# A change to a kernel

A Trainium2 kernel in Tile for eight cores. Each change is traced through the code before it is run; then its result is given, and at the end why.

## The inputs

From the reference program:

~~~python
kernel_name = 'mk_recurrent_d1_jaxref_r8_3ba1ff'
~~~

The reference program's inputs, by name, type and shape, before any split over the cores:

~~~text
L0_attn_hidden_states: bfloat16 [16, 256, 128]
L0_attn_w_dec_attn: bfloat16 [128, 128]
L0_attn_w_out: bfloat16 [128, 256]
L0_attn_b_out: bfloat16 [128]
L0_ffn_wqkv: bfloat16 [2, 128, 1536]
L0_ffn_q_scale: bfloat16 [2, 64]
L0_ffn_k_scale: bfloat16 [2, 64]
L0_ffn_wo: bfloat16 [2, 512, 128]
L0_ffn_ln_g: bfloat16 [2, 128]
L0_ffn_ln_b: bfloat16 [2, 128]
L0_ffn_w1: bfloat16 [2, 128, 682]
L0_ffn_b1: bfloat16 [2, 682]
L0_ffn_w2: bfloat16 [2, 341, 128]
L0_ffn_b2: bfloat16 [2, 128]
~~~

## The kernel

This version passes the check below. Parts that the changes do not touch are left out, as marked.

~~~python
from contextlib import ExitStack
import ml_dtypes
import numpy as np
from concourse import mybir
BF = mybir.dt.bfloat16
FH = mybir.dt.float16
F32 = mybir.dt.float32
AF = mybir.ActivationFunctionType
ALU = mybir.AluOpType
AX = mybir.AxisListType
ET = mybir.EngineType
EXPSET = "natural_log_exp_and_others"
GELUSET = "gelu_and_others"
NEG = -1e30
LNS = 2.0 ** 24
# ... lines 16 to 44 left out
    for col in range(256):
# ... lines 46 to 61 left out
        self.alts, self.deps, self.ps, self.tbl, self.release = alts, deps, ps, tbl, release
class Graph:
    def __init__(self):
        self.ops = []
    def op(self, eng, cost, fn, deps=(), ps=(), tbl=None, release=0.0, alts=()):
# ... lines 67 to 72 left out
        self.ops.append(o)
        return o
def build(E):
    G = Graph()
    op = G.op
    def PB():
        return Ps("big")
    def PM():
        return Ps("sm")
    def big(p):
        return E.big[p.slot]
# ... lines 84 to 143 stand in the diff
        tl = []
        for qk in range(2):
            tq = []
            for a in range(2):
                col = 4 * qk + 2 * l
# ... lines 149 to 164 stand in the diff
        for a in range(2):
            def f(l=l, a=a):
                E.POOL.tensor_copy(
                    out=E.wqp[l][:].rearrange("p (g a) (h d) -> p g a h d", a=2, h=4)[:, :, a],
                    in_=E.wq[l][:, 0:1024].rearrange("p (g h a d) -> p g a h d", g=4, h=4, a=2)[:, :, a],
                )
            def f2(l=l, a=a):
                E.DVE.tensor_copy(
                    out=E.wqp[l][:].rearrange("p (g a) (h d) -> p g a h d", a=2, h=4)[:, :, a],
                    in_=E.wq[l][:, 0:1024].rearrange("p (g h a d) -> p g a h d", g=4, h=4, a=2)[:, :, a],
                )
            pl.append(op("POOL", 0.55, f, release=(4.4 if l == 0 else 11.0), alts=[("DVE", 0.26, f2)]))
# ... lines 177 to 183 stand in the diff
        def f(l=l, p=p):
            for a in range(2):
                for c in range(3):
                    o = sm(p)[0:114, 3 * a + c : 3 * a + c + 1]
                    E.PE.matmul(o, lhsT=E.w1[l][:, a, 114 * c : 114 * c + 114], rhs=E.lnbb[:, l : l + 1],
                                start=True, stop=False, skip_group_check=True)
                    E.PE.matmul(o, lhsT=E.b1raw[:, l, a, 114 * c : 114 * c + 114], rhs=E.onesrow[:, 0:1],
                                start=False, stop=True, skip_group_check=True)
        t = op("PE", 1.3, f, [o_vt], [p], release=10.0 + 4 * l)
        def f(l=l, p=p):
            E.DVE.tensor_copy(out=E.b1c[:, l].rearrange("p a c -> p (a c)"), in_=sm(p)[0:114, 0:6])
        b1c_o.append(op("DVE", 0.08, f, [t], [p]))
    xT_o, xb_o = [], []
    for s in range(2):
        def f(s=s):
            for i in (2 * s, 2 * s + 1):
                E.POOL.tensor_scalar(
# ... lines 201 to 207 stand in the diff
                E.PE.transpose(sm(p)[:, 128 * u : 128 * u + 128], E.xn[:, 2 * s + u, :], E.eyef[:])
        t = op("PE", 0.43, f, [a], [p], release=10.0)
        def f(s=s, p=p):
            E.ACT.activation(
                out=E.xT[s][:].rearrange("p (t u) -> p u t", u=2),
                in_=sm(p)[:, 0:256].rearrange("p (u t) -> p u t", u=2), func=AF.Copy,
            )
        def f2(s=s, p=p):
            E.DVE.tensor_copy(
                out=E.xT[s][:].rearrange("p (t u) -> p u t", u=2),
# ... lines 218 to 220 left out
        def f(s=s):
            E.POOL.tensor_copy(out=E.xb[s][:], in_=E.xT[s][:])
        def f2(s=s):
            E.ACT.activation(out=E.xb[s][:], in_=E.xT[s][:], func=AF.Copy)
        xb_o.append(op("POOL", 0.4, f, [xT_o[s]], alts=[("ACT", 0.31, f2)]))
    def f():
        E.POOL.tensor_copy(out=E.wdf[:], in_=E.wdec[:])
        E.POOL.tensor_copy(out=E.woh[:], in_=E.wout[:])
    o_wd = op("POOL", 0.7, f, release=12.0)
    p = PM()
    def f(p=p):
        for k in range(2):
            E.PE.transpose(sm(p, FH)[:, 128 * k : 128 * k + 128], E.woh[:, 128 * k : 128 * k + 128], E.eye)
    t = op("PE", 0.22, f, [o_wd], [p])
    def f(p=p):
        E.DVE.tensor_copy(out=E.wT[:].rearrange("p a b -> p (a b)"), in_=sm(p, FH)[:, 0:256])
    o_wT = op("DVE", 0.2, f, [t], [p])
    sts_o = []
    for s in range(2):
        p = PM()
        def f(s=s, p=p):
            for u in range(2):
                E.PE.transpose(sm(p, FH)[:, 128 * u : 128 * u + 128], E.xb[s][:, 128 * u : 128 * u + 128], E.eye)
        t = op("PE", 0.22, f, [xb_o[s]], [p])
        def f(s=s, p=p):
            E.DVE.tensor_copy(out=E.xnat[s][:].rearrange("p a b -> p (a b)"), in_=sm(p, FH)[:, 0:256])
        def f2(s=s, p=p):
            E.ACT.activation(out=E.xnat[s][:].rearrange("p a b -> p (a b)"), in_=sm(p, FH)[:, 0:256], func=AF.Copy)
        o_xn = op("DVE", 0.2, f, [t], [p], alts=[("ACT", 0.264, f2)])
        p = PM()
        def f(s=s, p=p):
            E.PE.matmul(sm(p)[:, 0:256], lhsT=E.wdf[:], rhs=E.xT[s][:], start=True, stop=True)
        t = op("PE", 0.85, f, [xT_o[s], o_wd], [p])
        def f(s=s, p=p):
            E.ACT.activation(out=E.qf[s][:], in_=sm(p)[:, 0:256], func=AF.Copy)
        def f2(s=s, p=p):
            E.DVE.tensor_copy(out=E.qf[s][:], in_=sm(p)[:, 0:256])
        t = op("ACT", 0.264, f, [t], [p], alts=[("DVE", 0.33, f2)])
        p = PM()
        def f(s=s, p=p):
            x, qf, ps = E.xT[s], E.qf[s], sm(p)
            kw = dict(skip_group_check=True)
# ... lines 263 to 270 left out
            def f(s=s, p=p, u=u, sl=sl):
                E.DVE.tensor_reduce(out=E.nm[s][:, u : u + 1], in_=sm(p)[:, sl], axis=AX.X, op=ALU.max, negate=True)
            m = op("DVE", 0.2 + 0.13 * u, f, [t], [p])
            def f(s=s, p=p, u=u, sl=sl):
                E.ACT.activation(out=E.pr[s][:, sl], in_=sm(p)[:, sl], func=AF.Exp, bias=E.nm[s][:, u : u + 1],
                                 accum_out=E.nm[s][:, 2 + u : 3 + u])
# ... lines 277 to 285 left out
        def f(s=s, p=p):
            for k in range(3):
                E.PE.transpose(sm(p, FH)[:, 128 * k : 128 * k + 128], E.pr[s][:, 128 * k : 128 * k + 128], E.eye)
        t = op("PE", 0.32, f, [t], [p])
        def f(s=s, p=p):
            E.DVE.tensor_copy(out=E.prT[s][:], in_=sm(p, FH)[:, 0:384])
        def f2(s=s, p=p):
            E.ACT.activation(out=E.prT[s][:], in_=sm(p, FH)[:, 0:384], func=AF.Copy)
        t = op("DVE", 0.27, f, [t], [p], alts=[("ACT", 0.37, f2)])
        p = PM()
        def f(s=s, p=p):
            pc, prT, kw = sm(p), E.prT[s], dict(skip_group_check=True)
# ... lines 298 to 301 left out
        def f(s=s, p=p):
            E.ACT.activation(out=E.cT[s][:], in_=sm(p)[:, 0:256], func=AF.Copy)
        def f2(s=s, p=p):
            E.DVE.tensor_copy(out=E.cT[s][:], in_=sm(p)[:, 0:256])
        t = op("ACT", 0.264, f, [t], [p], alts=[("DVE", 0.33, f2)])
        p = PM()
        def f(s=s, p=p):
            kw = dict(skip_group_check=True)
            for u in range(2):
                o = sm(p)[:, 128 * u : 128 * u + 128]
                E.PE.matmul(o, lhsT=E.xb[s][:, u:256:2], rhs=E.wT[:, 0, :], start=True, stop=False, **kw)
                E.PE.matmul(o, lhsT=E.cT[s][:, u:256:2], rhs=E.wT[:, 1, :], start=False, stop=False, **kw)
                E.PE.matmul(o, lhsT=E.onesrow[:, 0:128], rhs=E.brow[:, 0, :], start=False, stop=True, **kw)
        t = op("PE", 0.64, f, [t, o_wT, xb_o[s]], [p])
        def f(s=s, p=p):
            E.DVE.tensor_copy(out=E.so[s][:], in_=sm(p)[:, 0:256])
        def f2(s=s, p=p):
            E.ACT.activation(out=E.so[s][:], in_=sm(p)[:, 0:256], func=AF.Copy)
        t = op("DVE", 0.33, f, [t], [p], alts=[("ACT", 0.264, f2)])
        def f(s=s):
            E.ACT.activation(out=E.sts[s][:], in_=E.so[s][:], func=AF.Tanh)
# ... lines 323 to 331 stand in the diff
                def f(s=s, l=l, i=i, p=p):
                    for g in range(2):
# ... lines 334 to 340 stand in the diff
                    E.ACT.activation(
                        out=E.qk[s][:, i].rearrange("p g a t -> p (g a t)"),
                        in_=big(p)[:].rearrange("p g t -> p (g t)"), func=AF.Copy,
                    )
                def f2(s=s, i=i, p=p):
                    E.DVE.tensor_copy(
                        out=E.qk[s][:, i].rearrange("p g a t -> p (g a t)"), in_=big(p)[:].rearrange("p g t -> p (g t)")
                    )
                ev.append(op("ACT", 0.904, f, [t], [p], alts=[("DVE", 1.13, f2)]))
# ... lines 350 to 354 left out
                def fe(eng, s=s, i=i):
# ... lines 356 to 363 left out
            for u in range(2):
                p = PM()
                def f(s=s, l=l, u=u, p=p):
                    E.PE.matmul(sm(p), lhsT=E.hsA[s][:, 128 * u : 128 * u + 128], rhs=E.wq[l][:, 1024:1536],
                                start=True, stop=True)
                t = op("PE", 0.43, f, hs_o, [p])
                def f(s=s, u=u, p=p):
                    E.ACT.activation(
                        out=E.val[s][:, u, :, 0:64], in_=sm(p).rearrange("p (h d) -> p h d", h=8), func=AF.Copy
                    )
                def f2(s=s, u=u, p=p):
# ... lines 375 to 379 left out
            for half in range(2):
                def fe(eng, s=s, half=half):
# ... lines 382 to 384 left out
                    else:
                        getattr(E, eng).tensor_copy(out=E.vsw[s][r], in_=E.val[s][r, 1 - half])
                o_vsw.append(op("POOL", 0.56, lambda fe=fe: fe("POOL"), [vo[1 - half]], alts=[
                    ("DVE", 0.21, lambda fe=fe: fe("DVE")), ("ACT", 0.53, lambda fe=fe: fe("ACT"))]))
            p = PM()
            def f(s=s, p=p):
                for g in range(4):
                    for a in range(2):
                        E.PE.matmul(
                            sm(p)[32 * g : 32 * g + 32, 0:256], lhsT=E.B("blk"), rhs=E.sq[s][:, g, a, :],
                            start=(a == 0), stop=(a == 1), skip_group_check=True,
                        )
# ... lines 397 to 405 stand in the diff
            def f(s=s, p=p):
                for g in range(4):
                    E.PE.matmul(
                        big(p)[:, g // 2, 256 * (g % 2) : 256 * (g % 2) + 256],
                        lhsT=E.H("selr", 128 * g, 128 * g + 128), rhs=E.rb[s][:], start=True, stop=True,
                        skip_group_check=True,
                    )
            t = op("PE", 0.85, f, [t], [p])
            def f(s=s, p=p):
                E.ACT.activation(
                    out=E.rbc[s][:].rearrange("p g t -> p (g t)"), in_=big(p)[:].rearrange("p g t -> p (g t)"),
                    func=AF.Copy,
                )
            def f2(s=s, p=p):
                E.DVE.tensor_copy(
                    out=E.rbc[s][:].rearrange("p g t -> p (g t)"), in_=big(p)[:].rearrange("p g t -> p (g t)")
                )
            o_rbc = op("ACT", 0.904, f, [t], [p], alts=[("DVE", 1.13, f2)])
            mul = []
            for i in range(2):
                def f(s=s, l=l, i=i):
                    c_ = E.ctab[l][:, i].unsqueeze(1).broadcast_to([128, 2, 2, 256])
                    E.DVE.tensor_tensor(out=E.t1[s][:, i], in0=E.qk[s][:, i], in1=c_, op=ALU.mult)
                def f2(s=s, l=l, i=i):
                    c_ = E.ctab[l][:, i].unsqueeze(1).broadcast_to([128, 2, 2, 256])
                    E.POOL.tensor_tensor(out=E.t1[s][:, i], in0=E.qk[s][:, i], in1=c_, op=ALU.mult)
                a = op("DVE", 0.602, f, [ev[i], tabs[l][i][0], tabs[l][i][2]], alts=[("POOL", 2.13, f2)])
                def f(s=s, l=l, i=i):
                    s_ = E.stab[l][:, i].unsqueeze(1).broadcast_to([128, 2, 2, 256])
                    E.DVE.tensor_tensor(out=E.t2[s][:, i], in0=E.qk[s][:, i][:, :, ::-1, :], in1=s_, op=ALU.mult)
                def f2(s=s, l=l, i=i):
                    s_ = E.stab[l][:, i].unsqueeze(1).broadcast_to([128, 2, 2, 256])
                    E.POOL.tensor_tensor(out=E.t2[s][:, i], in0=E.qk[s][:, i][:, :, ::-1, :], in1=s_, op=ALU.mult)
                b = op("DVE", 0.602, f, [ev[i], tabs[l][i][1], tabs[l][i][3]], alts=[("POOL", 2.13, f2)])
                def f(s=s, i=i):
                    E.DVE.tensor_tensor(out=E.t1[s][:, i], in0=E.t1[s][:, i], in1=E.t2[s][:, i], op=ALU.add)
                def f2(s=s, i=i):
                    E.POOL.tensor_tensor(out=E.t1[s][:, i], in0=E.t1[s][:, i], in1=E.t2[s][:, i], op=ALU.add)
# ... lines 444 to 458 left out
            t0 = op("PE", 1.7, f, [o_rbc], pp)
# ... lines 460 to 490 left out
            for u in range(2):
                p = PB()
                def f(s=s, u=u, p=p):
                    pT, val, vsw, pb = E.pT[s], E.val[s], E.vsw[s], big(p)
                    kw = dict(start=True, stop=True, skip_group_check=True)
# ... lines 496 to 508 left out
                def f(s=s, l=l, u=u, p=p):
# ... lines 510 to 512 left out
                    E.DVE.tensor_tensor(
                        out=E.on[s][:, u].rearrange("p (x h d) -> p x h d", x=2, h=4), in0=ov[:, :, :, 0:64],
                        in1=rec.unsqueeze(3).broadcast_to([128, 2, 4, 64]), op=ALU.mult,
                    )
                t = op("DVE", 0.85, f, [t], [p])
                def f(s=s, u=u, p=pt):
                    pov = sm(p, FH).rearrange("p (c t) -> p c t", c=4)
                    for c in range(4):
                        E.PE.transpose(pov[:, c, 128 * u : 128 * u + 128], E.on[s][:, u, 128 * c : 128 * c + 128], E.eye)
                to.append(op("PE", 0.43, f, [t], [pt]))
            def f(s=s, p=pt):
                E.ACT.activation(out=E.oT[s][:].rearrange("p c t -> p (c t)"), in_=sm(p, FH), func=AF.Copy)
            def f2(s=s, p=pt):
                E.DVE.tensor_copy(out=E.oT[s][:].rearrange("p c t -> p (c t)"), in_=sm(p, FH))
# ... lines 527 to 554 stand in the diff
            def f(s=s, p=p):
                E.PE.matmul(sm(p)[:, 256:512], lhsT=E.B("avg"), rhs=E.s2[s][:], start=True, stop=True, skip_group_check=True)
            t = op("PE", 0.22, f, [t], [p])
            def f(s=s, p=p):
                E.ACT.activation(out=E.rst[s][:], in_=sm(p)[:, 256:512], func=AF.Ln, bias=E.epsv[:, 0:1])
                E.ACT.activation(out=E.rst[s][:], in_=E.rst[s][:], func=AF.Exp, scale=-0.5)
            t = op("ACT", 0.82, f, [t], [p], tbl="E")
            def f(s=s, p=p):
                E.DVE.tensor_tensor(out=E.hn[s][:], in0=sm(p)[:, 0:256], in1=E.rst[s][:], op=ALU.mult)
# ... lines 564 to 572 left out
            hgo = []
            for c in range(3):
                def f(s=s, l=l, c=c, p=pg):
                    pbf = big(p)[:].rearrange("p b t -> p (b t)")
                    E.ACT.activation(out=E.gl[s][:, c], in_=pbf[0:114, 256 * c : 256 * c + 256], func=AF.Gelu,
                                     bias=E.b1c[:, l, 1, c : c + 1])
                t = op("ACT", 0.358, f, [tg, b1c_o[l]], [pg], tbl="G")
                def f(s=s, l=l, c=c, p=pa):
                    pbf = big(p)[:].rearrange("p b t -> p (b t)")
                    E.DVE.scalar_tensor_tensor(
                        out=E.hg[s][:, c], in0=pbf[0:114, 256 * c : 256 * c + 256], scalar=E.b1c[:, l, 0, c : c + 1],
                        in1=E.gl[s][:, c], op0=ALU.add, op1=ALU.mult,
                    )
                hgo.append(op("DVE", 0.396, f, [t, ta, b1c_o[l]], [pa]))
# ... lines 587 to 623 stand in the diff
                        for c in range(3):
                            E.PE.matmul(o, lhsT=E.hg[s][:, c, u:256:2], rhs=E.w2[1][:, c, :], start=False,
                                        stop=(c == 2), skip_group_check=True)
                t = op("PE", 0.64, f, hgo + [t0], [p])
                def f(s=s, p=p):
                    E.ACT.activation(out=E.th[s][:], in_=sm(p)[:, 0:256], func=AF.Tanh, scale=0.5)
                a = op("ACT", 0.264, f, [t], [p], tbl="G")
                def f(s=s, p=p):
                    E.DVE.scalar_tensor_tensor(out=E.gu[s][:], in0=sm(p)[:, 0:256], scalar=0.5, in1=E.sts[s][:],
                                               op0=ALU.mult, op1=ALU.mult)
                b = op("DVE", 0.335, f, [t, sts_o[s]], [p])
                def f(s=s):
                    E.DVE.tensor_tensor(out=E.gw[s][:], in0=E.gu[s][:], in1=E.xtok[:, s, :], op=ALU.add)
                c = op("DVE", 0.2, f, [b])
                def f(s=s):
                    E.DVE.tensor_tensor(out=E.gu[s][:], in0=E.gu[s][:], in1=E.th[s][:], op=ALU.mult)
                    E.DVE.tensor_tensor(out=E.mine[s][:], in0=E.gu[s][:], in1=E.gw[s][:], op=ALU.add)
                t = op("DVE", 0.5, f, [a, c])
                fin.append(op("POOL", 0.1, lambda s=s: E.send(s), [t]))
# ... lines 643 to 685 stand in the diff
    ACT, DVE, POOL, PE, SP = nc.scalar, nc.vector, nc.gpsimd, nc.tensor, nc.sync
    hid = ins["L0_attn_hidden_states"]
    wdec_d, wout_d, bout_d = ins["L0_attn_w_dec_attn"], ins["L0_attn_w_out"], ins["L0_attn_b_out"]
    wqkv_d, qs_d, ks_d = ins["L0_ffn_wqkv"], ins["L0_ffn_q_scale"], ins["L0_ffn_k_scale"]
    wo_d, lng_d, lnb_d = ins["L0_ffn_wo"], ins["L0_ffn_ln_g"], ins["L0_ffn_ln_b"]
    w1_d, b1_d, w2_d, b2_d = ins["L0_ffn_w1"], ins["L0_ffn_b1"], ins["L0_ffn_w2"], ins["L0_ffn_b2"]
# ... lines 692 to 699 left out
    offh, nh, ch_d = pack(["eye", "cen", "selr"], np.float16, "chc")
    offb, nb, cb_d = pack(["blk", "avg", "decm", "mm"], ml_dtypes.bfloat16, "cbc")
    rope_d = nc.inline_tensor(cc["rope"].astype(np.float16), name="ropec")
    eyef_d = nc.inline_tensor(cc["eye"].astype(np.float32), name="eyefc")
# ... lines 704 to 709 stand in the diff
        for p in o.ps:
            p.slot = PSLOT[p.id]
    with ExitStack() as es:
# ... lines 713 to 717 left out
        def T(shape, dt, name):
            t = cst.tile(shape, dt, name=name)
            setattr(E, name, t)
            return t
        def T2(shape, dt, name):
            ts = [cst.tile(shape, dt, name=f"{name}{s}") for s in range(2)]
            setattr(E, name, ts)
            return ts
        E.big = [psp.tile([128, 2, 512], F32, name=f"big{i}") for i in range(SLOTS["big"])]
        E.sm = [psp.tile([128, 512], F32, name=f"sm{i}") for i in range(SLOTS["sm"])]
# ... lines 728 to 736 left out
        T([128, 4, 256], FH, "rope")
        SP.dma_start(out=E.rope[:], in_=rope_d[:, :].rearrange("p (a t) -> p a t", a=4))
        T([8, 32], BF, "qraw")
        T([6, 128], BF, "lrow")
        T([1, 2, 2, 342], BF, "b1raw")
        T([1, 2, 128], BF, "brow")
        T2([128, 4, 128], BF, "wo")
        T2([128, 2, 342], BF, "w1")
        T2([114, 3, 128], BF, "w2")
        T([128, 128], BF, "wdec")
        T([128, 256], BF, "wout")
# ... lines 748 to 766 stand in the diff
            DVE.memset(E.w2[l][96:114, 2, :], 0.0)
        DVE.memset(E.onesrow[:], 1.0)
        for s in range(2):
            DVE.memset(E.hsA[s][64:128, 0:1], 0.0)
            DVE.memset(E.hsF[s][64:128, 0:1], 0.0)
            DVE.memset(E.val[s][:, :, :, 64:65], 1.0)
        POOL.dma_start(out=E.b1raw[:, :, :, 0:341], in_=b1_d.rearrange("(o l) (a f) -> o l a f", o=1, a=2))
        POOL.dma_start(out=E.brow[:, 0, :], in_=bout_d.rearrange("(o d) -> o d", o=1))
        POOL.dma_start(out=E.brow[:, 1, :], in_=b2_d[1:2, :])
        for l in range(2):
            if l == 1:
                SP.dma_start(out=E.wq[1][:], in_=wqkv_d[1])
            SP.dma_start(out=E.wo[l][:], in_=wo_d[l].rearrange("(c p) d -> p c d", p=128))
            SP.dma_start(out=E.w1[l][:, :, 0:341], in_=w1_d[l].rearrange("d (a f) -> d a f", a=2))
            SP.dma_start(out=E.w2[l][:, 0:2, :], in_=w2_d[l, 0:228].rearrange("(c p) d -> p c d", p=114))
            SP.dma_start(out=E.w2[l][0:113, 2, :], in_=w2_d[l, 228:341])
            if l == 0:
                SP.dma_start(out=E.eyef[:], in_=eyef_d[:, :])
                SP.dma_start(out=E.wdec[:], in_=wdec_d[:, :])
                SP.dma_start(out=E.wout[:], in_=wout_d[:, :])
        def H(k, a=0, b=None):
            lo, hi = offh[k]
            return ch[:, lo + a : (hi if b is None else lo + b)]
# ... lines 790 to 792 left out
        E.H, E.B, E.eye = H, B, H("eye")
        E.xt4 = E.xtok[:].rearrange("p s (u d) -> p (s u) d", u=2)
        T([128, 4, 6], F32, "stt")
        T([128, 4, 2], F32, "mv")
        T([128, 4], F32, "rs0")
# ... lines 798 to 804 stand in the diff
        T2([128, 2, 2, 256], FH, "stab")
        T2([128, 2, 342], FH, "w1g")
        T2([128, 8, 128], BF, "wqp")
        T([128, 128], F32, "wdf")
        T([128, 256], FH, "woh")
        T([128, 2, 128], FH, "wT")
        T([128, 4, 16], F32, "recs")
        for nm, shape, dt in (
            ("xT", [128, 256], F32), ("xb", [128, 256], FH), ("xnat", [128, 2, 128], FH), ("qf", [128, 256], F32),
            ("nm", [128, 4], F32), ("pr", [128, 384], FH), ("rc", [128, 2], F32), ("prT", [128, 384], FH),
            ("cT", [128, 256], FH), ("so", [128, 256], F32), ("sts", [128, 256], FH),
# ... lines 816 to 823 stand in the diff
            T2(shape, dt, nm)
        ov = out.rearrange("(r s) (p u) d -> p s r (u d)", r=8, u=2)
        box = {}
        def send(s):
            if not box:
                col = tc.collective(
                    replica_groups=[list(range(8))], shared_outs=[e[:] for e in E.every], sems=2
                )
                box["cm"], box["col"], box["n"] = col, col.__enter__(), []
            col = box["col"]
            col.remote_dma_broadcast_einops(
                E.every[s][:], E.mine[s][:], remote_sem=col.sems[s], repeat="R p f -> S p R f"
            )
            box["n"].append(s)
            if len(box["n"]) == 2:
                for k in box["n"]:
                    col.wait_inc(col.sems[k], 16, acquire=[E.every[k][:]])
                    SP.dma_start(out=ov[:, k], in_=E.every[k][:])
                box["cm"].__exit__(None, None, None)
        def warm(n, kind, slot):
# ... lines 844 to 846 left out
        E.send = send
# ... lines 848 to 857 left out
~~~

## The check

Each version is built for the chip and then run in the instruction-level simulator with its race detector on. The run must end, and the outputs must be finite and agree with the reference within bounds. A version can fail by a data race, a semaphore race, a deadlock, NaN or inf, wrong values, a read of memory that it has not written, or a refusal by the build. The simulator fills memory that was never written with NaN and refuses most reads of bytes that still belong to an earlier tile. Tile gives a tile its slot at its first write; tiles of one tag take their slots in the order in which the code first writes them, while other ready work may be reordered; a deadlock over slots is found when the kernel is built. The race detector takes semaphore waits and drains, with what follows from them, as order. Queue order serves between TensorE's matmuls and transposes, except in the row-tile case below; on another engine it does not order a compute instruction's write after an earlier compute instruction's read, whatever the distance. It also counts as data races, when nothing orders them, two engines on one PSUM bank and 32-partition quadrant, reads included; two matmuls from different row tiles of one tiling mode into one bank and quadrant; and two Pool instructions in which different Q7 cores both read or both write the same 16 partitions, the cores being counted from each operand's start partition. A wait on an engine's compute instruction covers its earlier compute instructions. Most reads of SBUF or PSUM bytes last written under another tensor's name are refused, padding included.

## Change 1, to the kernel above

~~~diff
--- before.py
+++ after.py
@@ -84,60 +84,69 @@
     def sm(p, dt=F32):
         t = E.sm[p.slot]
         return t[:] if dt == F32 else t[:].bitcast(dt)
-    def f():
-        for i in range(4):
-            E.DVE.bn_stats(out=E.stt[:, i, :], in_=E.xt4[:, i, :])
-        for i in range(4):
-            E.DVE.bn_aggr(out=E.mv[:, i, :], in_=E.stt[:, i, :])
-    o_bn = op("DVE", 1.15, f, release=2.3)
-    def f():
-        E.ACT.activation(out=E.rs0[:], in_=E.mv[:, :, 1], func=AF.Ln, bias=E.epsv[:, 0:1])
-        E.ACT.activation(out=E.rs0[:], in_=E.rs0[:], func=AF.Exp, scale=-0.5)
-    o_rs = op("ACT", 0.45, f, [o_bn], tbl="E")
-    xh_o, hs0 = [], []
+    def res(o, hs, up, first):
+        r = slice(64 * up, 64 * up + 64)
+        E.PE.matmul(o[r, 0:256], lhsT=E.eye[r, r], rhs=hs[r, up : 256 + up], start=first, stop=bool(up),
+                    skip_group_check=True)
+    xh_o, hs0, o_rs = [], [], []
     for s in range(2):
+        def f(s=s):
+            for i in (2 * s, 2 * s + 1):
+                E.DVE.bn_stats(out=E.stt[:, i, :], in_=E.xt4[:, i, :])
+            for i in (2 * s, 2 * s + 1):
+                E.DVE.bn_aggr(out=E.mv[:, i, :], in_=E.stt[:, i, :])
+        t = op("DVE", 0.56, f, release=2.3)
+        def f(s=s):
+            r = E.rs0[:, 2 * s : 2 * s + 2]
+            E.ACT.activation(out=r, in_=E.mv[:, 2 * s : 2 * s + 2, 1], func=AF.Ln, bias=E.epsv[:, 0:1])
+            E.ACT.activation(out=r, in_=r, func=AF.Exp, scale=-0.5)
+        o_rs.append(op("ACT", 0.45, f, [t], tbl="E"))
         def f(s=s):
             for i in (2 * s, 2 * s + 1):
                 E.DVE.tensor_scalar(
                     out=E.xh[:, i, :], in0=E.xt4[:, i, :], scalar1=E.mv[:, i, 0:1], scalar2=E.rs0[:, i : i + 1],
                     op0=ALU.subtract, op1=ALU.mult,
                 )
-        xh_o.append(op("DVE", 0.45, f, [o_rs]))
+        xh_o.append(op("DVE", 0.45, f, [o_rs[s]]))
         p = PM()
         def f(s=s, p=p):
             for u in range(2):
                 E.PE.transpose(sm(p, FH)[:, 128 * u : 128 * u + 128], E.xh[:, 2 * s + u, :], E.eye)
         t = op("PE", 0.22, f, [xh_o[s]], [p])
-        def f(s=s, p=p):
-            pv = sm(p, FH)[:, 0:256].rearrange("p (u t) -> p t u", u=2)
-            E.DVE.tensor_copy(out=E.hsA[s][0:64, :].rearrange("p (t u) -> p t u", u=2), in_=pv[0:64])
-        def f2(s=s, p=p):
-            pv = sm(p, FH)[:, 0:256].rearrange("p (u t) -> p t u", u=2)
-            E.ACT.activation(out=E.hsA[s][0:64, :].rearrange("p (t u) -> p t u", u=2), in_=pv[0:64], func=AF.Copy)
-        a = op("DVE", 0.33, f, [t], [p], alts=[("ACT", 0.27, f2)])
-        def f(s=s, p=p):
-            pv = sm(p, FH)[:, 0:256].rearrange("p (u t) -> p t u", u=2)
-            E.ACT.activation(out=E.hsA[s][64:128, 1:256:2], in_=pv[64:128, :, 0], func=AF.Copy)
-            E.ACT.activation(out=E.hsA[s][64:128, 2:256:2], in_=pv[64:128, 0:127, 1], func=AF.Copy)
-        def f2(s=s, p=p):
-            pv = sm(p, FH)[:, 0:256].rearrange("p (u t) -> p t u", u=2)
-            E.DVE.tensor_copy(out=E.hsA[s][64:128, 1:256:2], in_=pv[64:128, :, 0])
-            E.DVE.tensor_copy(out=E.hsA[s][64:128, 2:256:2], in_=pv[64:128, 0:127, 1])
-        b = op("ACT", 0.32, f, [t], [p], alts=[("DVE", 0.4, f2)])
-        hs0.append([a, b])
+        def fe(eng, up, s=s, p=p):
+            if up:
+                o = E.hsA[s][64:128, 1:257].rearrange("p (t u) -> p t u", u=2)
+            else:
+                o = E.hsA[s][0:64, 0:256].rearrange("p (t u) -> p t u", u=2)
+            i_ = sm(p, FH)[64 * up : 64 * up + 64, 0:256].rearrange("p (u t) -> p t u", u=2)
+            if eng == "ACT":
+                E.ACT.activation(out=o, in_=i_, func=AF.Copy)
+            else:
+                E.DVE.tensor_copy(out=o, in_=i_)
+        hs0.append([
+            op("DVE", 0.33, lambda fe=fe, up=up: fe("DVE", up), [t], [p], alts=[
+                ("ACT", 0.27, lambda fe=fe, up=up: fe("ACT", up))])
+            for up in range(2)
+        ])
     def f():
         E.DVE.tensor_copy(
             out=E.qrep[:].rearrange("p (h d) -> p h d", h=4), in_=E.qraw[:].unsqueeze(1).broadcast_to([8, 4, 32])
         )
-    o_qr = op("DVE", 0.1, f, release=6.5)
+    o_qr = op("DVE", 0.1, f, release=4.6)
     p = PM()
     def f(p=p):
         E.PE.matmul(sm(p)[:, 0:8], lhsT=E.qrep[:], rhs=E.eye[0:8, 0:8], start=True, stop=True, skip_group_check=True)
-        E.PE.matmul(sm(p)[:, 8:14], lhsT=E.lrow[:], rhs=E.eye[0:6, 0:6], start=True, stop=True, skip_group_check=True)
     t = op("PE", 0.1, f, [o_qr], [p])
     def f(p=p):
-        E.DVE.tensor_copy(out=E.vt[:, 0:14], in_=sm(p)[:, 0:14])
-        E.DVE.tensor_copy(out=E.lnbb[:], in_=E.vt[:, 10:12])
+        E.DVE.tensor_copy(out=E.vtq[:], in_=sm(p)[:, 0:8])
+    o_vtq = op("DVE", 0.08, f, [t], [p])
+    p = PM()
+    def f(p=p):
+        E.PE.matmul(sm(p)[:, 0:6], lhsT=E.lrow[:], rhs=E.eye[0:6, 0:6], start=True, stop=True, skip_group_check=True)
+    t = op("PE", 0.1, f, [], [p], release=7.0)
+    def f(p=p):
+        E.DVE.tensor_copy(out=E.vtl[:], in_=sm(p)[:, 0:6])
+        E.DVE.tensor_copy(out=E.lnbb[:], in_=E.vtl[:, 2:4])
     o_vt = op("DVE", 0.2, f, [t], [p])
     tabs, perm, w1g_o, b1c_o = [], [], [], []
     for l in range(2):
@@ -149,16 +158,16 @@
                 def f(l=l, qk=qk, a=a, col=col):
                     E.DVE.tensor_scalar(
                         out=E.ctab[l][:, qk, a, :], in0=E.rope[:, 2 * qk, :],
-                        scalar1=E.vt[:, col + a : col + a + 1], scalar2=None, op0=ALU.mult,
-                    )
-                tq.append(op("DVE", 0.196, f, [o_vt], release=5.5))
+                        scalar1=E.vtq[:, col + a : col + a + 1], scalar2=None, op0=ALU.mult,
+                    )
+                tq.append(op("DVE", 0.196, f, [o_vtq], release=5.5))
                 def f(l=l, qk=qk, a=a, col=col):
                     E.DVE.tensor_scalar(
                         out=E.stab[l][:, qk, a, :], in0=E.rope[:, 2 * qk + 1, :],
-                        scalar1=E.vt[:, col + 1 - a : col + 2 - a], scalar2=(-1.0 if a == 0 else 1.0),
+                        scalar1=E.vtq[:, col + 1 - a : col + 2 - a], scalar2=(-1.0 if a == 0 else 1.0),
                         op0=ALU.mult, op1=ALU.mult,
                     )
-                tq.append(op("DVE", 0.196, f, [o_vt], release=5.5))
+                tq.append(op("DVE", 0.196, f, [o_vtq], release=5.5))
             tl.append(tq)
         tabs.append(tl)
         pl = []
@@ -177,7 +186,7 @@
         perm.append(pl)
         def f(l=l):
             E.DVE.tensor_scalar(
-                out=E.w1g[l][:], in0=E.w1[l][:], scalar1=E.vt[:, 8 + l : 9 + l], scalar2=None, op0=ALU.mult
+                out=E.w1g[l][:], in0=E.w1[l][:], scalar1=E.vtl[:, l : l + 1], scalar2=None, op0=ALU.mult
             )
         w1g_o.append(op("DVE", 0.31, f, [o_vt], release=10.0 + 4 * l))
         p = PM()
@@ -201,7 +210,7 @@
                     out=E.xn[:, i, :], in0=E.xt4[:, i, :], scalar1=E.mv[:, i, 0:1], scalar2=E.rs0[:, i : i + 1],
                     op0=ALU.subtract, op1=ALU.mult,
                 )
-        a = op("POOL", 0.8, f, [o_rs])
+        a = op("POOL", 1.53, f, [o_rs[s]])
         p = PM()
         def f(s=s, p=p):
             for u in range(2):
@@ -323,9 +332,8 @@
         sts_o.append(op("ACT", 0.31, f, [t], tbl="G"))
     fin = []
     for s in range(2):
-        x_o, hs_o = xT_o[s], hs0[s]
+        hs_o = hs0[s]
         for l in range(2):
-            xin = "xT" if l == 0 else "x2"
             ev, sqo = [], []
             for i in range(2):
                 p = PB()
@@ -334,7 +342,7 @@
                         for a in range(2):
                             E.PE.matmul(
                                 big(p)[:, g, 256 * a : 256 * a + 256], lhsT=E.wqp[l][:, 2 * (2 * i + g) + a, :],
-                                rhs=E.hsA[s][:], start=(a == 0), stop=(a == 1), skip_group_check=True,
+                                rhs=E.hsA[s][:, 0:256], start=(a == 0), stop=(a == 1), skip_group_check=True,
                             )
                 t = op("PE", 0.85, f, hs_o + perm[l], [p])
                 def f(s=s, i=i, p=p):
@@ -397,9 +405,15 @@
             t = op("PE", 0.5, f, sqo, [p])
             def f(s=s, p=p):
                 E.DVE.tensor_scalar(out=E.r[s][:], in0=sm(p)[:, 0:256], scalar1=1e-24, scalar2=None, op0=ALU.max)
-            t = op("DVE", 0.33, f, [t], [p])
-            def f(s=s):
-                E.ACT.activation(out=E.r[s][:], in_=E.r[s][:], func=AF.Ln, scale=LNS)
+            def f2(s=s, l=l, p=p):
+                E.ACT.activation(out=E.r[s][:], in_=sm(p)[:, 0:256], func=AF.Relu, bias=E.epsv[:, 2:3])
+                E.relu.add((s, l))
+            t = op("DVE", 0.33, f, [t], [p], alts=[("ACT", 0.36, f2)])
+            def f(s=s, l=l):
+                if (s, l) in E.relu:
+                    E.ACT.activation(out=E.r[s][:], in_=E.r[s][:], func=AF.Ln, scale=LNS, bias=E.epsv[:, 3:4])
+                else:
+                    E.ACT.activation(out=E.r[s][:], in_=E.r[s][:], func=AF.Ln, scale=LNS)
                 E.ACT.activation(out=E.rb[s][:], in_=E.r[s][:], func=AF.Exp, scale=-0.5, bias=E.epsv[:, 1:2])
             t = op("ACT", 0.85, f, [t], tbl="E")
             p = PB()
@@ -527,28 +541,28 @@
             t = op("ACT", 0.904, f, to, [pt], alts=[("DVE", 1.13, f2)])
             p = PM()
             def f(s=s, l=l, p=p):
+                res(sm(p), E.hsA[s], 0, True)
                 for c in range(4):
-                    E.PE.matmul(sm(p)[:, 0:256], lhsT=E.wo[l][:, c, :], rhs=E.oT[s][:, c, :], start=(c == 0), stop=(c == 3))
-            t = op("PE", 0.85, f, [t], [p])
-            def f(s=s, p=p, xin=xin):
-                E.DVE.tensor_tensor(out=E.x1[s][:], in0=sm(p)[:, 0:256], in1=getattr(E, xin)[s][:], op=ALU.add)
-            o_x1 = op("DVE", 0.335, f, [t, x_o], [p])
-            def fe(eng, up, s=s):
-                o = E.hsF[s][64:128, 1:256] if up else E.hsF[s][0:64, :]
-                i_ = E.x1[s][64:128, 0:255] if up else E.x1[s][0:64, :]
+                    E.PE.matmul(sm(p)[:, 0:256], lhsT=E.wo[l][:, c, :], rhs=E.oT[s][:, c, :], start=False,
+                                stop=False, skip_group_check=True)
+                res(sm(p), E.hsA[s], 1, False)
+            t = op("PE", 1.2, f, [t] + hs_o, [p])
+            def fe(eng, up, s=s, p=p):
+                o = E.hsF[s][64:128, 1:257] if up else E.hsF[s][0:64, 0:256]
+                i_ = sm(p)[64 * up : 64 * up + 64, 0:256]
                 if eng == "ACT":
                     E.ACT.activation(out=o, in_=i_, func=AF.Copy)
                 else:
-                    getattr(E, eng).tensor_copy(out=o, in_=i_)
-            a, b = [
-                op("DVE", 0.2, lambda fe=fe, up=up: fe("DVE", up), [o_x1], alts=[
-                    ("ACT", 0.307, lambda fe=fe, up=up: fe("ACT", up)), ("POOL", 0.4, lambda fe=fe, up=up: fe("POOL", up))])
+                    E.DVE.tensor_copy(out=o, in_=i_)
+            hf = [
+                op("DVE", 0.331, lambda fe=fe, up=up: fe("DVE", up), [t], [p], alts=[
+                    ("ACT", 0.264, lambda fe=fe, up=up: fe("ACT", up))])
                 for up in range(2)
             ]
             p = PM()
             def f(s=s, p=p):
-                E.PE.matmul(sm(p)[:, 0:256], lhsT=E.H("cen"), rhs=E.hsF[s][:], start=True, stop=True, skip_group_check=True)
-            t = op("PE", 0.22, f, [a, b], [p])
+                E.PE.matmul(sm(p)[:, 0:256], lhsT=E.H("cen"), rhs=E.hsF[s][:, 0:256], start=True, stop=True, skip_group_check=True)
+            t = op("PE", 0.22, f, hf, [p])
             def f(s=s, p=p):
                 E.ACT.activation(out=E.s2[s][:], in_=sm(p)[:, 0:256], func=AF.Square)
             t = op("ACT", 0.264, f, [t], [p])
@@ -587,37 +601,39 @@
             if l == 0:
                 p = PM()
                 def f(s=s, l=l, p=p):
+                    res(sm(p), E.hsF[s], 0, True)
                     for c in range(3):
-                        E.PE.matmul(sm(p)[:, 0:256], lhsT=E.w2[l][:, c, :], rhs=E.hg[s][:, c, :], start=(c == 0), stop=(c == 2))
-                t = op("PE", 0.64, f, hgo, [p])
-                def f(s=s, l=l, p=p):
-                    E.DVE.scalar_tensor_tensor(
-                        out=E.x2[s][:], in0=sm(p)[:, 0:256], scalar=E.vt[:, 12 + l : 13 + l], in1=E.x1[s][:],
-                        op0=ALU.add, op1=ALU.add,
-                    )
-                x_o = op("DVE", 0.396, f, [t], [p])
-                def fe(eng, up, s=s):
-                    o = E.hsA[s][64:128, 1:256] if up else E.hsA[s][0:64, :]
-                    i_ = E.x2[s][64:128, 0:255] if up else E.x2[s][0:64, :]
+                        E.PE.matmul(sm(p)[:, 0:256], lhsT=E.w2[l][:, c, :], rhs=E.hg[s][:, c, :], start=False,
+                                    stop=False, skip_group_check=True)
+                    res(sm(p), E.hsF[s], 1, False)
+                t = op("PE", 1.0, f, hgo, [p])
+                def fe(eng, up, s=s, l=l, p=p):
+                    o = E.hsA[s][64:128, 1:257] if up else E.hsA[s][0:64, 0:256]
+                    i_ = sm(p)[64 * up : 64 * up + 64, 0:256]
+                    b = E.vtl[64 * up : 64 * up + 64, 4 + l : 5 + l]
                     if eng == "ACT":
-                        E.ACT.activation(out=o, in_=i_, func=AF.Copy)
+                        E.ACT.activation(out=o, in_=i_, func=AF.Identity, bias=b)
                     else:
-                        getattr(E, eng).tensor_copy(out=o, in_=i_)
-                a, b = [
-                    op("DVE", 0.2, lambda fe=fe, up=up: fe("DVE", up), [x_o], alts=[
-                        ("ACT", 0.307, lambda fe=fe, up=up: fe("ACT", up)), ("POOL", 0.4, lambda fe=fe, up=up: fe("POOL", up))])
+                        E.DVE.tensor_scalar(out=o, in0=i_, scalar1=b, scalar2=None, op0=ALU.add)
+                hs_o = [
+                    op("DVE", 0.331, lambda fe=fe, up=up: fe("DVE", up), [t], [p], alts=[
+                        ("ACT", 0.358, lambda fe=fe, up=up: fe("ACT", up))])
                     for up in range(2)
                 ]
-                hs_o = [a, b]
             else:
                 p = PM()
                 def f(s=s, p=p):
                     kw = dict(skip_group_check=True)
                     for u in range(2):
-                        o = sm(p)[:, 128 * u : 128 * u + 128]
-                        E.PE.matmul(o, lhsT=E.x1[s][:, u:256:2], rhs=E.eyef[:], start=(u == 0), stop=False, **kw)
-                        E.PE.matmul(o, lhsT=E.onesrow[:, 0:128], rhs=E.brow[:, 1, :], start=False, stop=False, **kw)
-                t0 = op("PE", 1.1, f, [o_x1], [p])
+                        E.PE.matmul(sm(p)[:, 128 * u : 128 * u + 64], lhsT=E.hsF[s][0:64, u:256:2],
+                                    rhs=E.eye[0:64, 0:64], start=(u == 0), stop=False, **kw)
+                    for u in range(2):
+                        E.PE.matmul(sm(p)[:, 128 * u : 128 * u + 128], lhsT=E.onesrow[:, 0:128], rhs=E.brow[:, 1, :],
+                                    start=False, stop=False, **kw)
+                    for u in range(2):
+                        E.PE.matmul(sm(p)[:, 128 * u + 64 : 128 * u + 128], lhsT=E.hsF[s][64:128, u + 1 : 257 : 2],
+                                    rhs=E.eye[64:128, 64:128], start=False, stop=False, **kw)
+                t0 = op("PE", 0.8, f, hf, [p])
                 def f(s=s, p=p):
                     for u in range(2):
                         o = sm(p)[:, 128 * u : 128 * u + 128]
@@ -643,43 +659,47 @@
     return G.ops
 SLOTS = {"big": 3, "sm": 2}
 ORDER = [
-    (0, 0), (1, 0), (2, 0), (21, 0), (6, 0), (3, 0), (22, 0), (4, 0), (5, 0), (7, 0), (43, 0), (9, 1), (8, 1), (87,
-    0), (39, 0), (204, 0), (10, 0), (88, 0), (84, 0), (205, 1), (11, 0), (92, 0), (89, 1), (85, 0), (12, 0), (19,
-    0), (86, 0), (207, 0), (17, 0), (20, 0), (30, 0), (18, 0), (208, 0), (15, 0), (201, 0), (13, 0), (106, 1), (93,
-    0), (101, 0), (96, 0), (202, 0), (16, 0), (206, 2), (203, 0), (14, 0), (97, 0), (35, 0), (223, 0), (98, 0),
-    (213, 0), (47, 0), (105, 0), (94, 2), (214, 0), (219, 1), (99, 0), (107, 0), (215, 0), (102, 0), (100, 0), (222,
-    0), (216, 0), (90, 0), (103, 0), (218, 1), (209, 0), (91, 0), (109, 0), (108, 0), (210, 0), (104, 0), (212, 2),
-    (40, 0), (224, 0), (217, 0), (110, 0), (34, 0), (41, 1), (211, 0), (220, 0), (44, 0), (112, 0), (24, 0), (42,
-    0), (221, 0), (111, 0), (226, 0), (25, 0), (225, 0), (31, 0), (45, 0), (23, 0), (227, 0), (46, 0), (95, 1), (32,
-    0), (36, 0), (33, 0), (113, 0), (229, 0), (50, 0), (52, 0), (51, 0), (114, 0), (228, 0), (116, 0), (117, 0),
-    (115, 0), (53, 0), (230, 0), (231, 0), (118, 0), (233, 0), (119, 0), (234, 0), (232, 0), (120, 0), (235, 0),
-    (121, 0), (236, 0), (122, 0), (123, 2), (29, 0), (28, 0), (124, 0), (237, 0), (125, 0), (126, 0), (238, 0),
-    (127, 0), (239, 0), (240, 2), (241, 0), (128, 0), (242, 0), (27, 0), (26, 0), (243, 0), (129, 0), (244, 0),
-    (130, 0), (37, 0), (245, 0), (246, 0), (38, 0), (69, 0), (133, 0), (248, 0), (54, 0), (134, 0), (135, 0), (252,
-    0), (131, 0), (55, 0), (136, 0), (250, 0), (247, 0), (70, 0), (132, 0), (249, 0), (137, 0), (253, 0), (251, 0),
-    (56, 0), (138, 0), (139, 0), (254, 0), (140, 0), (144, 0), (255, 0), (141, 0), (257, 0), (146, 0), (256, 0),
-    (145, 1), (264, 0), (261, 0), (142, 0), (162, 0), (258, 0), (163, 1), (262, 0), (143, 2), (259, 0), (279, 0),
-    (280, 0), (260, 0), (164, 1), (263, 2), (265, 0), (159, 0), (270, 0), (271, 0), (158, 1), (281, 0), (272, 0),
-    (153, 0), (154, 0), (276, 0), (155, 0), (273, 0), (275, 0), (266, 0), (274, 0), (160, 1), (156, 0), (277, 0),
-    (157, 0), (283, 0), (282, 0), (278, 0), (267, 0), (269, 0), (165, 0), (268, 2), (147, 0), (284, 0), (161, 0),
-    (148, 0), (152, 1), (149, 0), (286, 0), (57, 0), (58, 0), (166, 0), (285, 0), (59, 0), (150, 1), (167, 0), (151,
-    1), (287, 0), (169, 0), (71, 0), (288, 0), (168, 0), (290, 0), (74, 0), (289, 0), (291, 0), (75, 0), (170, 0),
-    (173, 0), (171, 0), (292, 0), (293, 0), (174, 0), (72, 0), (172, 0), (175, 0), (73, 0), (176, 0), (76, 0), (294,
-    0), (295, 0), (77, 0), (297, 0), (177, 0), (296, 0), (78, 1), (298, 0), (178, 0), (299, 0), (179, 0), (67, 0),
-    (180, 0), (300, 0), (68, 0), (301, 0), (181, 0), (182, 0), (302, 0), (183, 0), (304, 0), (184, 0), (79, 0),
-    (303, 0), (80, 1), (185, 0), (60, 0), (186, 0), (61, 0), (62, 0), (311, 0), (305, 0), (63, 1), (188, 0), (306,
-    0), (48, 0), (307, 0), (49, 0), (309, 0), (308, 0), (81, 0), (192, 0), (310, 0), (187, 0), (82, 1), (190, 0),
-    (312, 0), (193, 0), (83, 0), (64, 0), (191, 0), (313, 0), (314, 0), (65, 1), (189, 0), (194, 0), (66, 0), (315,
-    0), (316, 0), (195, 0), (317, 0), (196, 0), (197, 0), (198, 0), (199, 0), (200, 0)
+    (0, 0), (6, 0), (1, 0), (7, 0), (2, 0), (43, 0), ('warm', 13, 'big', 0), (3, 0), (26, 1), (4, 1), (8, 0), (5,
+    1), (25, 1), (47, 0), ('warm', 2, 'big', 0), (9, 0), (94, 0), (11, 1), (10, 0), (91, 0), (95, 0), (12, 0), (205,
+    0), (92, 0), (99, 0), (13, 0), (202, 0), (14, 0), (18, 0), (206, 0), (15, 0), (35, 0), (96, 0), (93, 1), (22,
+    0), (36, 0), (19, 0), (23, 0), (203, 0), (207, 2), (21, 0), (97, 0), (88, 0), (31, 0), (223, 0), (109, 1), (210,
+    0), (89, 0), (204, 2), (98, 1), (17, 0), (211, 0), (105, 0), (90, 0), ('warm', 4, 'big', 0), (214, 0), (219, 0),
+    (38, 0), (215, 1), (212, 0), (20, 0), (220, 0), (216, 0), ('warm', 2, 'big', 0), (100, 0), (51, 0), (106, 0),
+    (39, 0), (101, 1), ('warm', 1, 'big', 0), (217, 0), (24, 0), (102, 0), (224, 0), (221, 1), (44, 0), (107, 0),
+    (218, 0), ('warm', 1, 'big', 1), (103, 0), (225, 0), (104, 0), (227, 0), (226, 0), (110, 1), (222, 0), (45, 0),
+    (46, 1), (108, 0), (208, 0), (228, 0), (209, 0), (16, 0), (27, 0), (28, 0), (111, 0), (230, 0), (56, 0), (29,
+    0), (213, 2), (112, 0), (113, 0), (229, 0), (57, 1), (40, 0), (32, 0), (114, 0), (33, 0), (30, 0), (34, 0), (37,
+    0), (234, 0), (116, 0), (48, 0), (235, 0), (58, 0), (115, 0), (231, 0), (61, 0), (49, 0), (232, 0), (120, 0),
+    (62, 0), (50, 0), (236, 0), (121, 0), (233, 0), (117, 0), (237, 0), (59, 0), (118, 0), (60, 0), ('warm', 2,
+    'big', 0), (122, 0), (119, 0), (63, 0), (238, 0), (123, 0), (240, 0), (239, 1), ('warm', 1, 'big', 0), (124, 0),
+    (241, 0), (126, 0), (242, 0), (125, 0), ('warm', 1, 'big', 0), (243, 0), (127, 0), (128, 0), (244, 0), ('warm',
+    1, 'big', 0), (129, 0), (130, 0), (245, 0), ('warm', 3, 'big', 0), (246, 0), (131, 0), (247, 0), (132, 0), (73,
+    0), (52, 0), (248, 0), (74, 1), (138, 0), (249, 0), (75, 0), (250, 0), (53, 0), (134, 0), (251, 0), (252, 0),
+    (41, 0), (76, 0), (136, 0), (253, 0), (42, 0), (78, 0), (254, 0), (77, 0), (133, 0), (256, 0), (255, 1), (79,
+    0), (135, 0), (257, 0), (137, 0), (260, 0), (139, 0), (258, 0), (80, 0), (140, 0), (261, 0), (263, 0), (275, 1),
+    (141, 0), (274, 0), (142, 1), (264, 0), (262, 2), ('warm', 3, 'big', 0), (143, 0), (259, 0), (279, 0), (146, 0),
+    (276, 0), (149, 0), (144, 0), (269, 0), (278, 0), (147, 0), (270, 0), (145, 1), (280, 0), ('warm', 3, 'big', 2),
+    (151, 0), (271, 0), (148, 2), (165, 0), (152, 0), ('warm', 3, 'big', 2), (272, 0), (150, 0), (161, 0), (153, 0),
+    (155, 0), (273, 0), (265, 0), (154, 1), (164, 1), (156, 0), (81, 0), (157, 0), (277, 0), (282, 0), (281, 0),
+    (266, 0), (158, 0), (82, 0), (267, 2), (166, 0), (283, 0), (159, 0), (268, 1), (160, 0), (71, 0), (64, 0), (285,
+    0), (72, 0), (167, 0), (83, 0), (84, 0), (65, 0), (168, 0), (284, 0), (162, 0), (163, 0), (286, 0), (169, 0),
+    (287, 0), (85, 0), (171, 0), (289, 0), (86, 0), (288, 0), (290, 0), (170, 0), (54, 0), (291, 0), (55, 1), (175,
+    0), (292, 0), (66, 0), (172, 0), (176, 0), (67, 0), (293, 0), (173, 0), (177, 0), (295, 1), (174, 0), (294, 1),
+    (178, 1), (296, 0), (297, 0), ('warm', 1, 'big', 0), (298, 0), (179, 0), (299, 0), (180, 0), (181, 1), (300, 0),
+    ('warm', 1, 'big', 0), (182, 0), (195, 0), (183, 0), (184, 0), (302, 0), (185, 0), (301, 0), (186, 0), ('warm',
+    2, 'big', 1), (187, 0), (68, 0), (303, 0), (307, 0), (69, 0), (305, 0), (308, 0), (87, 0), (188, 0), (306, 0),
+    (191, 0), (309, 0), (304, 0), (189, 0), (193, 0), (192, 0), (310, 0), (70, 0), (190, 0), (312, 0), (311, 0),
+    (194, 0), (313, 0), ('warm', 3, 'big', 1), (196, 0), (314, 0), (197, 0), (198, 0), (315, 0), (199, 0), (200, 0),
+    (201, 0)
 ]
 PSLOT = {
-    12: 0, 28: 1, 44: 0, 96: 0, 148: 0, 160: 0, 176: 1, 192: 0, 200: 0, 208: 1, 216: 0, 240: 1, 248: 0, 256: 0, 268:
-    0, 276: 1, 284: 0, 308: 1, 316: 1, 324: 0, 336: 2, 348: 0, 360: 0, 368: 1, 384: 0, 396: 0, 436: 2, 437: 0, 452:
-    2, 460: 0, 464: 0, 480: 0, 496: 0, 516: 0, 520: 2, 548: 1, 564: 2, 576: 1, 588: 1, 596: 1, 612: 1, 624: 1, 664:
-    1, 665: 2, 680: 0, 688: 1, 692: 1, 708: 0, 724: 0, 744: 1, 748: 0, 776: 1, 804: 2, 816: 1, 828: 0, 836: 1, 852:
-    1, 864: 1, 904: 1, 905: 0, 920: 2, 928: 1, 932: 1, 948: 1, 964: 1, 984: 1, 988: 0, 1016: 1, 1032: 1, 1044: 0,
-    1056: 1, 1064: 1, 1080: 1, 1092: 2, 1132: 0, 1133: 2, 1148: 0, 1156: 1, 1160: 2, 1176: 0, 1192: 1, 1212: 0,
-    1216: 2, 1244: 1
+    12: 0, 36: 1, 52: 1, 60: 0, 112: 0, 164: 0, 176: 1, 192: 0, 208: 0, 216: 1, 224: 1, 232: 1, 256: 1, 264: 1, 272:
+    1, 284: 0, 292: 1, 300: 1, 324: 1, 332: 0, 340: 1, 352: 1, 364: 0, 376: 0, 384: 1, 400: 1, 412: 2, 452: 2, 453:
+    0, 468: 2, 476: 0, 480: 1, 496: 0, 508: 0, 528: 2, 532: 0, 560: 0, 572: 0, 584: 1, 596: 0, 604: 1, 620: 1, 632:
+    2, 672: 2, 673: 0, 688: 1, 696: 1, 700: 0, 716: 1, 728: 1, 748: 1, 752: 0, 780: 0, 808: 2, 820: 1, 832: 1, 840:
+    1, 856: 1, 868: 0, 908: 1, 909: 0, 924: 0, 932: 0, 936: 1, 952: 1, 964: 1, 984: 0, 988: 1, 1016: 0, 1028: 2,
+    1040: 1, 1052: 1, 1060: 0, 1076: 1, 1088: 2, 1128: 1, 1129: 0, 1144: 1, 1152: 0, 1156: 1, 1172: 0, 1184: 0,
+    1204: 0, 1208: 2, 1236: 1
 }
 def kernel(tc, ins, outs):
     nc = tc.nc
@@ -704,6 +724,7 @@
     class Env:
         pass
     E = Env()
+    E.relu = set()
     E.ACT, E.DVE, E.POOL, E.PE, E.SP = ACT, DVE, POOL, PE, SP
     ops = build(E)
     for o in ops:
@@ -748,19 +769,21 @@
         T([128, 128], F32, "eyef")
         POOL.dma_start(out=E.qraw[0:4, :], in_=qs_d.rearrange("l (a d) -> (l a) d", a=2))
         POOL.dma_start(out=E.qraw[4:8, :], in_=ks_d.rearrange("l (a d) -> (l a) d", a=2))
-        POOL.dma_start(out=E.lrow[0:2, :], in_=lng_d[:, :])
-        POOL.dma_start(out=E.lrow[2:4, :], in_=lnb_d[:, :])
-        POOL.dma_start(out=E.lrow[4:6, :], in_=b2_d[:, :])
-        T([128, 2], F32, "epsv")
+        ACT.dma_start(out=E.lrow[0:2, :], in_=lng_d[:, :])
+        ACT.dma_start(out=E.lrow[2:4, :], in_=lnb_d[:, :])
+        ACT.dma_start(out=E.lrow[4:6, :], in_=b2_d[:, :])
+        T([128, 4], F32, "epsv")
         T([1, 256], BF, "onesrow")
-        T2([128, 256], FH, "hsA")
-        T2([128, 256], FH, "hsF")
+        T2([128, 257], FH, "hsA")
+        T2([128, 257], FH, "hsF")
         T2([128, 2, 8, 65], FH, "val")
         T2([128, 8, 65], FH, "vsw")
         T([128, 512], FH, "wz")
         DVE.memset(E.wz[:], 0.0)
         DVE.memset(E.epsv[:, 0:1], 1e-5)
         DVE.memset(E.epsv[:, 1:2], HALF_LN_LNS)
+        DVE.memset(E.epsv[:, 2:3], -1e-24)
+        DVE.memset(E.epsv[:, 3:4], LNS * 1e-24)
         DVE.memset(E.b1raw[:], 0.0)
         for l in range(2):
             DVE.memset(E.w1[l][:, :, 341:342], 0.0)
@@ -798,7 +821,8 @@
         T([128, 4, 128], FH, "xh")
         T([128, 4, 128], F32, "xn")
         T([8, 128], BF, "qrep")
-        T([128, 16], F32, "vt")
+        T([128, 8], F32, "vtq")
+        T([128, 6], F32, "vtl")
         T([128, 2], BF, "lnbb")
         T([114, 2, 2, 3], F32, "b1c")
         T2([128, 2, 2, 256], FH, "ctab")
@@ -816,8 +840,7 @@
             ("qk", [128, 2, 2, 2, 256], FH), ("sq", [128, 4, 2, 256], BF), ("r", [128, 256], F32),
             ("rb", [128, 256], FH), ("rbc", [128, 4, 256], FH), ("t1", [128, 2, 2, 2, 256], FH),
             ("t2", [128, 2, 2, 2, 256], FH), ("qkr", [128, 2, 2, 2, 256], FH), ("pT", [128, 4, 2, 256], BF),
-            ("on", [128, 2, 512], FH), ("oT", [128, 4, 256], FH), ("x1", [128, 256], F32), ("x2", [128, 256], F32),
-            ("s2", [128, 256], BF), ("rst", [128, 256], F32), ("hn", [128, 256], FH), ("gl", [114, 3, 256], FH),
+            ("on", [128, 2, 512], FH), ("oT", [128, 4, 256], FH), ("s2", [128, 256], BF), ("rst", [128, 256], F32), ("hn", [128, 256], FH), ("gl", [114, 3, 256], FH),
             ("hg", [114, 3, 256], FH), ("th", [128, 256], FH), ("gu", [128, 256], FH), ("gw", [128, 256], FH),
             ("mine", [128, 256], BF), ("every", [128, 8, 256], BF),
         ):
~~~

### Trace

1. The hunks in order.
 - Setup: `res` added; bn and rs0 split per s; hsA written through 1:257 views.
 - `vt` becomes `vtq` [128,8] and `vtl` [128,6], each with its own PSUM group.
 - Tables and w1g read the new names; xn waits on `o_rs[s]`.
 - The qk matmul reads `hsA[:, 0:256]`.
 - `r` gains an ACT Relu alternative, with `E.relu` and epsv columns 2 and 3.
 - The wo group takes the residual through `res` on sm cols 0:256; x1 goes, and hsF is written from PSUM.
 - The l=0 w2 group does the same; the l=1 group uses hsF against eye.
 - ORDER gains warm entries; PSLOT has new entries.
 - lrow DMAs move to ACT; epsv is [128,4]; hsA and hsF are 257 wide; x1 and x2 are dropped.

2. Per-s statistics. For s=1, `E.mv[:, 2:4, 1]` is read after i=2,3 were aggregated, and rs0 2:4 feeds xh 2 and 3. Each column has one writer before its reader; Tile adds the waits.

3. hsA at width 257. Is column 0 of the upper half, or column 256, left unwritten? `DVE.memset(E.hsA[s][64:128, 0:1], 0.0)` fills column 0 and the up=1 write fills 1..256. The lower half gets 0..255. Lower column 256 is unwritten, but `hs[r, up : 256 + up]` with up=0 stops at 255, and up=1 reads rows 64–127, columns 1..256. The views `p (t u) -> p t u` and `p (u t) -> p t u` are both [64,128,2]. No NaN arises here.

4. vtl columns: lrow rows 0–1 are g, 2–3 lnb, 4–5 b2. `vtl[:, 2:4]` is lnb, `vtl[:, l]` is g, `4 + l` is b2. The tables use vtq 0..7: l=1, qk=1 gives col 6, so 6 and 7. Indices match. Moving the lrow DMAs from Pool to ACT changes their queue and descriptor generator, not the data they load.

5. The Relu path: relu(x − 1e-24), then Ln(LNS·y + LNS·1e-24), equals Ln(LNS·max(x, 1e-24)). Membership in `E.relu` is set when op 101 is emitted; op 102 comes later in ORDER. Both epsv constants have memsets.

6. Row tiles in the new groups. Do two row tiles of one mode meet in one bank and quadrant? `res` up=0 writes partitions 0–63 and up=1 writes 64–127: different quadrants. In the l=1 group both K=64 matmuls write all 128 partitions, but the two `onesrow` matmuls (K=1, another tiling mode) stand between them. The printed code separates the same-mode pair; how the detector treats a mode change is not shown.

7. Evacuations. `hf` up=0 reads quadrants 0–1 and up=1 quadrants 2–3, so DVE and ACT together touch different quadrants. No Pool alternative remains on these PSUM reads. A [64,1] bias on Identity and a pointer scalar on `tensor_scalar` are legal.

8. Accumulation flags in the wo group. The order is `res(..., 0, True)`, four matmuls with `start=False`, `res(..., 1, False)`. Who clears the written bits for partitions 64–127? Only the first matmul has start, with output `o[0:64, 0:256]`. The Trainium skill's PSUM page states that a first_mm matmul clears its bank only over the 32-partition quadrants it writes: here quadrants 0 and 1. For quadrants 2 and 3 the first wo matmul adds wherever an older matmul left the bit set. The deleted code had `start=(c == 0)` on all 128 partitions.

9. Are those bits clear by chance? The Ps ids used here are four times the number of their first op: op 3 has id 12, op 9 id 36, op 88 id 352. For s=0, l=0 the wo op is 124 (id 496, slot 0). The last slot-0 user before it is pt (id 476, slot 0), fp16 transposes in ops 119 and 122. By the same page such transposes clear the bits and did not set them on their outputs. Here stale data is overwritten, so this instance can be right.

10. The s=1 instance. Its ops are 114 higher: wo is op 238, id 952, `952: 1`; pt is id 932, `932: 0`, the other bank. Which op wrote sm slot 1 last before op 238? Walking ORDER back: 63, 119, 122 (slot 0), warm on big, 60, 118, 59, 237, 117 (id 468, big), 233 (slot 0), 121, 236 (slot 0), 50, 62, 120 (big), 232, 49, 61, 231 (id 924, big), 115, then 58. Op 58 has id 232, `232: 1`. It is the group created after `qf` for s=0, whose softmax reductions are ops 59 and 61. It is an fp32 group with a printed 384-column consumer (`pr` is [128,384]), so columns 0:256 carry set bits on all four quadrants. Its matmul lines 263 to 270 are left out, but `tensor_reduce` and Exp read 128 partitions of it.

11. Follow op 238. The up=0 `res` clears and overwrites partitions 0–63. The first wo matmul finds bits set on 64–127 and adds to the old scores; the later ones and `res` up=1 add more. Channels 64–127 of the s=1 hidden state are residual + attention + raw scores. `hf` copies that into hsF, and it is then the residual of all later stages. Nothing here is non-finite: the scores are finite fp32. The reads stay within the fixed tile `sm1`, so no other tensor's bytes are named.

12. The l=0 w2 group has the same shape: start on 0–63 only, then `start=False` on 128 partitions. Op 140 (id 560, slot 0) and op 254 (id 1016, slot 0) have the same exposure; the wo groups of l=1 (ids 716 and 1172) too. If any slot holds earlier fp32 data whose written bits are still set in those columns, it adds there as well.

13. ORDER's warm tuples: lines 848 to 857, which walk ORDER, are left out, and nothing is concluded from them.

14. Weighing. Columns and new names close or lean safe; row tiles stay open in the l=1 group. The uncleared quadrants 2 and 3 follow from emission order and slots, and TensorE writes in program order, so the error occurs on every schedule. It raises no error; the comparison with the reference would meet it. The remaining doubt is whether the simulator clears by quadrant or over the whole bank. Forecast: finite but wrong outputs.

Verdict before the run: it gives wrong values (chance of passing: 36 in 100).

### Result

The version produced NaN or inf.

~~~text
concourse.bass_interp.WorkerFailure: Worker process crashed during simulation: 1 (exit code 1), 2 (exit code 1), 3 (exit code 1), 4 (exit code 1), 5 (exit code 1), 6 (exit code 1), 7 (exit code 1), 8 (exit code 1)
Worker 1 raised bass_rust.NonfiniteError: hsF1_142 has 2080 nonfinite elements, 6.34765625%
(The other workers' errors are in this exception's `raised`, and on stderr.)
~~~

## Why change 1 failed

Another version passed the same check. Against the failing version (the hunks that bear on the fault; 2 others are left out):

~~~diff
--- before.py
+++ after.py
@@ -84,9 +84,9 @@
     def sm(p, dt=F32):
         t = E.sm[p.slot]
         return t[:] if dt == F32 else t[:].bitcast(dt)
-    def res(o, hs, up, first):
+    def res(o, hs, up):
         r = slice(64 * up, 64 * up + 64)
-        E.PE.matmul(o[r, 0:256], lhsT=E.eye[r, r], rhs=hs[r, up : 256 + up], start=first, stop=bool(up),
+        E.PE.matmul(o[r, 0:256], lhsT=E.eye[:, r], rhs=hs[:, up : 256 + up], start=False, stop=bool(up),
                     skip_group_check=True)
     xh_o, hs0, o_rs = [], [], []
     for s in range(2):
@@ -541,11 +541,12 @@
             t = op("ACT", 0.904, f, to, [pt], alts=[("DVE", 1.13, f2)])
             p = PM()
             def f(s=s, l=l, p=p):
-                res(sm(p), E.hsA[s], 0, True)
                 for c in range(4):
-                    E.PE.matmul(sm(p)[:, 0:256], lhsT=E.wo[l][:, c, :], rhs=E.oT[s][:, c, :], start=False,
+                    E.PE.matmul(sm(p)[:, 0:256], lhsT=E.wo[l][:, c, :], rhs=E.oT[s][:, c, :], start=(c == 0),
                                 stop=False, skip_group_check=True)
-                res(sm(p), E.hsA[s], 1, False)
+                    if c == 0:
+                        res(sm(p), E.hsA[s], 0)
+                res(sm(p), E.hsA[s], 1)
             t = op("PE", 1.2, f, [t] + hs_o, [p])
             def fe(eng, up, s=s, p=p):
                 o = E.hsF[s][64:128, 1:257] if up else E.hsF[s][0:64, 0:256]
@@ -601,11 +602,12 @@
             if l == 0:
                 p = PM()
                 def f(s=s, l=l, p=p):
-                    res(sm(p), E.hsF[s], 0, True)
                     for c in range(3):
-                        E.PE.matmul(sm(p)[:, 0:256], lhsT=E.w2[l][:, c, :], rhs=E.hg[s][:, c, :], start=False,
+                        E.PE.matmul(sm(p)[:, 0:256], lhsT=E.w2[l][:, c, :], rhs=E.hg[s][:, c, :], start=(c == 0),
                                     stop=False, skip_group_check=True)
-                    res(sm(p), E.hsF[s], 1, False)
+                        if c == 0:
+                            res(sm(p), E.hsF[s], 0)
+                    res(sm(p), E.hsF[s], 1)
                 t = op("PE", 1.0, f, hgo, [p])
                 def fe(eng, up, s=s, l=l, p=p):
                     o = E.hsA[s][64:128, 1:257] if up else E.hsA[s][0:64, 0:256]
~~~

The output projection's PSUM group starts with `res(sm(p), E.hsA[s], 0, True)`, which writes only `o[0:64, 0:256]`. The Trainium skill's PSUM page says that a first_mm matmul clears written bits only in the 32-partition quadrants it writes. Quadrants 2 and 3 keep theirs, so the first `E.wo` matmul, with `start=False`, adds to old contents there.

`hsF1` is s=1, whose first such group is op 238 (id 952, slot 1). In `ORDER`, the last earlier group in that slot is op 58 (id 232), the s=0 decoder scores. They likely carry the mask `NEG = -1e30`: finite in fp32, but infinite once `hf` writes it to the fp16 `hsF`. The counts agree: 2080 is 64·65/2, a triangle over 64 partitions, and 6.34765625% of 128·256, the shape of the `cen` matmul's operand `E.hsF[s][:, 0:256]`.

The repair cures it: `start=(c == 0)` moves to the first 128-partition matmul, and `res` always uses `start=False`. The w2 group gets the same cure.

A chip would be harmed too: that page gives this rule as measured on trn2, with wrong numbers and no error. The failing kernel was not run on one.

The trace in hindsight. Steps 8 to 10 reached the cause, the operation and the stale group. Step 11 went wrong: "Nothing here is non-finite: the scores are finite fp32." It assumed that the leftovers were ordinary scores and followed them into `hsF` without asking what the copy's dtype does to them.

Three printed facts were not joined. `NEG = -1e30` stands at the top and `decm` is among the packed constants, so the score group likely holds masked entries. `T2([128, 257], FH, "hsF")` makes the destination fp16. `hf` copies `sm(p)` straight into it. A value near -1e30 is far outside fp16, so the copy makes an infinity before any output could be compared. Step 14 inherited the error and ranked wrong values first.

Step 14 also doubted whether the simulator clears by quadrant or by whole bank; the result fits clearing by quadrant. Step 12's w2 exposure is the same fault and is gone from the passing version; that site was not run separately.

To carry over. When a residual matmul becomes the first of a PSUM group, check that its `start=True` output covers every quadrant the later matmuls write. If not, trace the slot's previous contents, masks included, into the dtype of the next copy.
